# A change to a kernel

A Trainium2 kernel in raw Bass. Each change is traced through the code before it is run; then its result is given, and at the end why.

## The inputs

From the reference program:

~~~python
kernel_name = 'mk_macaron_d2_jaxref_r8_3252b5'
~~~

The reference program's inputs, by name, type and shape:

~~~text
L0_attn_x: float32 [16, 256, 128]
L0_attn_w_qkv: float32 [384, 128]
L0_attn_w_gated: float32 [128, 128]
L0_attn_w_proj: float32 [128, 128]
L0_attn_gn_weight: float32 [128]
L0_attn_gn_bias: float32 [128]
L0_ffn_rW1: float32 [128, 512]
L0_ffn_rb1: float32 [512]
L0_ffn_rW2: float32 [512, 512]
L0_ffn_rb2: float32 [512]
L0_ffn_rW3: float32 [512, 8]
L0_ffn_rb3: float32 [8]
L0_ffn_eW1: float32 [8, 128, 512]
L0_ffn_eb1: float32 [8, 512]
L0_ffn_eW2: float32 [8, 512, 128]
L0_ffn_eb2: float32 [8, 128]
L1_attn_w_qkv: float32 [384, 128]
L1_attn_w_proj: float32 [128, 128]
L1_attn_b_proj: float32 [128]
L1_ffn_wq: float32 [128, 128]
L1_ffn_wk: float32 [128, 128]
L1_ffn_wv: float32 [128, 128]
L1_ffn_wp: float32 [128, 128]
L1_ffn_wo: float32 [128, 128]
L1_ffn_ln1_g: float32 [128]
L1_ffn_ln1_b: float32 [128]
L1_ffn_ln2_g: float32 [128]
L1_ffn_ln2_b: float32 [128]
L1_ffn_sel_w: float32 [128, 32]
L1_ffn_keys: float32 [32, 128, 128]
L1_ffn_values: float32 [32, 128, 128]
~~~

## The kernel

This version passes the check below. Parts that the changes do not touch are left out, as marked.

~~~python
from contextlib import ExitStack
import numpy as np
import concourse.bass as bass
from concourse import mybir
F32 = mybir.dt.float32
F32R = mybir.dt.float32r
BF16 = mybir.dt.bfloat16
U32 = mybir.dt.uint32
I32 = mybir.dt.int32
ALU = mybir.AluOpType
ACT = mybir.ActivationFunctionType
AX = mybir.AxisListType
P = 128
B, T, C = 16, 256, 128
TT = T // P
H, HD = 16, 8
# ... lines 17 to 19 left out
E1, TOPK = 32, 4
SORTS, FILL = 2, 8
# ... lines 22 to 25 left out
BEFORE = B // SORTS
# ... lines 27 to 33 left out
class Ring:
    def __init__(self, psum, filled, emptied, per, banks):
        self.psum, self.filled, self.emptied, self.per, self.banks = psum, filled, emptied, per, banks
    def nth(self, item, k):
        return item[0] * self.per + k + 1
    def bank(self, item, k):
        return self.psum[:, (item[1] * self.per + k) % self.banks, :]
    def done(self, item, k):
        return self.nth(item, k) + self.banks
class Pool_:
# ... lines 44 to 50 left out
    def sb(self, name, shape, dt=F32):
        return self.ctx.enter_context(self.nc.sbuf_tensor(f"{self.tag}_{name}", shape, dt))
    def ps(self, name, shape, dt=F32):
        return self.ctx.enter_context(self.nc.psum_tensor(f"{self.tag}_{name}", shape, dt))
    def sem(self, name):
        self.sems.append(self.nc.alloc_semaphore(f"{self.tag}_{name}"))
        return self.sems[-1]
# ... lines 58 to 61 left out
def before(item, n=1):
# ... lines 63 to 65 left out
def routed_ffn(nc, tag, x_sb, k, w):
    G, GT, NB = B // 2, 4, 4
    S = E0 * CAP
# ... lines 69 to 74 left out
    with ExitStack() as ctx:
# ... lines 76 to 79 left out
        xt = a.sb("xt", [P, W])
# ... lines 81 to 98 left out
        orders = {"ra": [], "rv": [], "ea": [], "ev": []}
# ... lines 100 to 135 left out
        def ring(name):
            taken = a.sem(f"{name}_taken")
            names = {item for item, _ in orders[name]}
            return Bench(a.ps(name, [P, 2, 512]), a.sem(f"{name}_filled"), {item: taken for item in names}, orders[name])
        ra, rv, ea, ev = ring("ra"), ring("rv"), ring("ea"), ring("ev")
        ra_taken, rv_taken, ea_taken, ev_taken = ra.emptied["x"], rv.emptied["h1"], ea.emptied["slots"], ev.emptied["slots"]
        (ln_stats, ln_aggr, ln_veps, ln_rstd, xn_ready, top_ready, lg_ready, ex_ready, den_step, sc_ready, best_step,
         mask_step, off_ready, d_ready, g_ready, padded, xt_ready, h1_ready, zeroed, ks_zeroed) = [a.sem(n) for n in (
             "ln_stats ln_aggr ln_veps ln_rstd xn_ready top_ready lg_ready ex_ready den_step sc_ready best_step "
             "mask_step off_ready d_ready g_ready padded xt_ready h1_ready zeroed ks_zeroed").split()]
        zero, zero_set, zero_in = a.sb("zero", [P, FILL * C]), a.sem("zero_set"), a.sem("zero_in")
# ... lines 147 to 162 left out
        def _(pe):
# ... lines 164 to 234 left out
            def count(g):
# ... lines 236 to 584 left out
                nc.vector.tensor_tensor(pos[:, :, :], rv.bank("count", g)[:, 0:GT * E0].rearrange("p (t e) -> p t e", t=GT),
                                        off[:, :, :], ALU.add).then_inc(rv_taken, 1)
# ... lines 587 to 774 left out
class Desk:
    def __init__(self, psum, filled, emptied, fills, banks):
        self.psum, self.filled, self.emptied, self.banks = psum, filled, emptied, banks
# ... lines 778 to 787 left out
    def nth(self, it, name):
        return self._place(it, name)[0] + 1
    def bank(self, it, name):
        return self.psum[:, self._place(it, name)[1] % self.banks, :]
    def done(self, it, name):
        return self.nth(it, name) + self.banks
# ... lines 794 to 829 left out
class Bench:
    def __init__(self, psum, filled, emptied, order, banks=2):
        self.psum, self.filled, self.emptied, self.order, self.banks = psum, filled, emptied, order, banks
# ... lines 833 to 836 left out
    def bank(self, name, i):
        return self.psum[:, self.place[name, i] % self.banks, :]
    def full(self, eng, name, i):
        eng.wait_ge(self.filled, self.place[name, i] + 1)
    def done(self, eng, name, i):
        eng.wait_ge(self.emptied[name], self.turn[name, i])
# ... lines 843 to 845 left out
def retention(nc, tag, x_sb, k, io):
# ... lines 847 to 849 left out
    with ExitStack() as ctx:
# ... lines 851 to 856 left out
        xn, xt = a.sb("xn", [P, TT, C]), a.sb("xt", [P, T])
        qp, kp = a.sb("qp", [P, 2, T]), a.sb("kp", [P, 2, T])
        qk, rest = a.sb("qk", [P, 2, T]), a.sb("rest", [P, 2, T])
# ... lines 860 to 876 left out
        desk_taken, desk_turned = a.sem("desk_taken"), a.sem("desk_turned")
        emptied = {name: desk_taken for name in ("xt", "o", "gm", "v", "gv", "g")}
        emptied.update(q=desk_turned, k=desk_turned)
        desk = Bench(a.ps("desk", [P, 2, 512]), a.sem("desk_filled"), emptied, order)
        (loaded, vm_zero, ln_stats, ln_aggr, ln_veps, ln_rstd, xn_ready, q_ready, k_ready, part0, rest0,
         part1, parts_ready, bounced, stacked, sd_filled, so_filled, masked, copied, av_done, y_stats, y_aggr, dm_ready,
         qv_ready, y_veps, y_rstd, ga_ready, nb_ready, yn_ready, gated_ready, x_done, gnw_ready) = [a.sem(n) for n in (
# ... lines 884 to 893 left out
        def _(sp):
            for dst, src in ((w0[:, :, :], io["w0"].rearrange("p (n c) -> p n c", c=C)), (rope[:, :, :], io["rope"]),
                             (group[:, :], io["group"]), (gnw[:, 0:1], io["gnw"]), (causal[:, :], io["causal"]),
                             (gnb[:, :], io["gnb"]), (wp[:, :], io["w0p"])):
                sp.dma_start(dst, src).then_inc(loaded, 16)
            for i in range(B):
# ... lines 900 to 907 left out
                for u, dst in enumerate((qs, ks)):
                    sp.dma_start(dst[0:USED, par, :, :].rearrange("s h t -> s (h t)"),
                                 scratch[par, u].rearrange("n (d h) t -> (n d) (h t)", h=H)).then_inc(stacked, 16)
# ... lines 911 to 1026 left out
        def _(act):
# ... lines 1028 to 1035 left out
            def small(s, n):
# ... lines 1037 to 1043 left out
                if i is not None:
# ... lines 1045 to 1049 left out
                    copy(parts[:, par, 0, :, :], qk[:, :, :]).then_inc(part0, 1)
# ... lines 1051 to 1186 left out
        def _(pool):
# ... lines 1188 to 1200 left out
            def small(s, n):
# ... lines 1202 to 1230 left out
                if i is not None:
# ... lines 1232 to 1235 left out
                    nc.gpsimd.tensor_tensor(qk[:, 0, :], qp[:, 0, :], qp[:, 1, :], ALU.add).then_inc(q_ready, 1)
                i = at(s, n, 14)
                if i is not None:
                    desk.done(pool, "k", i)
                    nc.gpsimd.tensor_tensor(qk[:, 1, :], kp[:, 0, :], kp[:, 1, :], ALU.add).then_inc(k_ready, 1)
# ... lines 1241 to 1247 left out
def positions_weights(nc, a, io, w):
    w.selw, w.ln = a.sb("selw", [P, E1]), a.sb("ln", [P, 4])
    w.ws = a.sb("ws", [ROWS, 2, H, C], BF16)
    w.small_loaded, w.small_count = a.sem("small_loaded"), 32
    w.wp_loaded, w.wp_split, w.wp_bounced, w.ws_stacked, w.ws_zeroed = [a.sem(n) for n in (
        "wp_loaded", "wp_split", "wp_bounced", "ws_stacked", "ws_zeroed")]
    scratch = nc.dram_tensor("wp_scratch", (6, P, C), BF16, kind="Internal").ap()
    def load(sp):
        sp.dma_start(w.wp[:, :, :], io["wp"]).then_inc(w.wp_loaded, 16)
        sp.dma_start(w.selw[:, :], io["selw"]).then_inc(w.small_loaded, 16)
        sp.dma_start(w.ln[:, :], io["ln"]).then_inc(w.small_loaded, 16)
# ... lines 1259 to 1281 left out
def relative_ffn(nc, tag, x_sb, k, w, io, ahead=None, then=None, out=None):
    with ExitStack() as ctx:
        opening = Opening(nc, Pool_(nc, ctx, f"{tag}o"), k, w, io)
# ... lines 1285 to 1291 left out
class Forerun:
    COUNT = 2
    QK, REST = (14, 27), (17, 29)
    def __init__(self, nc, a, tag, x_sb, k, io, room):
        self.nc, self.k, self.io = nc, k, io
# ... lines 1297 to 1307 left out
        self.xn, self.xt = part(T).rearrange("p (t c) -> p t c", c=C), part(T)
        self.qk, self.rest = [part(2 * T).rearrange("p (u t) -> p u t", t=T) for _ in range(2)]
        self.parts = part(3 * T).bitcast(BF16).rearrange("p (n u t) -> p n u t", n=3, t=T)
        self.scratch = nc.dram_tensor(f"{tag}_scratch", (2, 2, 6, P, T), BF16, kind="Internal").ap()
        (self.loaded, self.wq_scaled, self.ln_stats, self.ln_aggr, self.ln_veps, self.ln_rstd, self.xn_ready, self.filled, self.taken,
         self.rest0, self.part1, self.parts_ready, self.bounced, self.stacked) = [a.sem(n) for n in (
# ... lines 1314 to 1322 left out
    def read(self, sp, i):
        sp.wait_ge(self.bounced, (i + 1) * BOUNCED)
        for u, dst in enumerate((self.k.qs, self.k.ks)):
            sp.dma_start(dst[0:USED, i, :, :].rearrange("s h t -> s (h t)"),
                         self.scratch[i % 2, u].rearrange("n (d h) t -> (n d) (h t)", h=H)).then_inc(self.stacked, 16)
# ... lines 1328 to 1355 left out
    def scalar(self, act, e, bank):
        nc = self.nc
        for i in range(self.COUNT):
# ... lines 1359 to 1364 left out
            if e == self.QK[i]:
# ... lines 1366 to 1370 left out
                nc.scalar.activation(self.qk[:, :, :].rearrange("p u t -> p (u t)"), bank, ACT.Copy).then_inc(self.taken, 1)
# ... lines 1372 to 1415 left out
def plain_attention(nc, tag, x_sb, k, io, begun, lead, room):
# ... lines 1417 to 1423 left out
    with ExitStack() as ctx:
# ... lines 1425 to 1427 left out
        xn, xt = a.sb("xn", [P, TT, C]), a.sb("xt", [P, T])
        qk, rest = a.sb("qk", [P, 2, T]), a.sb("rest", [P, 2, T])
# ... lines 1430 to 1440 left out
        y_sb, rz, yn, ynt = a.sb("y_sb", [P, 2, T]), a.sb("rz", [P, 2, 2 * QUAD, 2]), a.sb("yn", [P, TT, C]), a.sb("ynt", [P, T])
# ... lines 1442 to 1449 left out
        desk_taken, yn_ready = a.sem("desk_taken"), a.sem("yn_ready")
        emptied = {name: desk_taken for name in ("m0", "m1", "xt", "v", "qk", "yb", "o", "lxt", "lqk", "lv")}
        emptied["yt"] = yn_ready
        desk = Bench(a.ps("desk", [P, 2, 512]), a.sem("desk_filled"), emptied, order)
# ... lines 1454 to 1456 left out
        (loaded, picked, vm_zero, vm_ready, ones_set, ones_copied, third_clear, sr_filled, nm_ready, split, mf_clear, st_filled, pr_ready, av_done, y_copied,
         rz_ready, bias_added, x_done) = [a.sem(n) for n in (
             "loaded picked vm_zero vm_ready ones_set ones_copied third_clear sr_filled nm_ready split mf_clear st_filled pr_ready av_done y_copied "
             "rz_ready bias_added x_done").split()]
        moved = [a.sem(f"moved{n}") for n in range(2)]
# ... lines 1462 to 1476 left out
        def _(sp):
# ... lines 1478 to 1493 left out
            for s in range(MADE, B + 3):
# ... lines 1495 to 1498 left out
                if MADE <= s < B:
# ... lines 1500 to 1506 left out
                    for u, dst in enumerate((queries(s), keys(s))):
                        sp.dma_start(dst[0:USED, :, :].rearrange("s h t -> s (h t)"),
                                     scratch[s % 2, u].rearrange("n (d h) t -> (n d) (h t)", h=H)).then_inc(stacked, 16)
# ... lines 1510 to 1661 left out
        def _(act):
# ... lines 1663 to 1683 left out
            def small(s, n):
# ... lines 1685 to 1715 left out
                if i is not None:
# ... lines 1717 to 1722 left out
                    copy(qk[:, :, :].rearrange("p u t -> p (u t)"), desk.bank("qk", i)).then_inc(desk_taken, 1)
# ... lines 1724 to 1916 left out
class Lead:
    def __init__(self, nc, a, tag, x_sb, k, w, io):
        self.nc, self.k, self.w, self.io = nc, k, w, io
# ... lines 1920 to 1922 left out
        self.src = a.sb("src", [P, B, TT, C])
# ... lines 1924 to 1926 left out
        self.xn, self.xt = a.sb("xn", [P, TT, C]), a.sb("xt", [P, T])
        self.qk, self.rest = a.sb("qk", [P, 2, T]), a.sb("rest", [P, 2, T])
# ... lines 1929 to 1931 left out
        (self.loaded, self.wq_scaled, self.vm_zero, self.pe_split, self.ln_stats, self.ln_aggr, self.ln_veps, self.ln_rstd,
         self.ln_minus, self.ln_shift, self.src_ready, self.xn_ready, self.rest1, self.part2, self.parts_ready, self.bounced, self.stacked, self.passed) = [
             a.sem(n) for n in (
# ... lines 1935 to 1940 left out
        io = self.io
# ... lines 1942 to 1951 left out
    def read(self, sp, i):
        sp.wait_ge(self.bounced, (i + 1) * BOUNCED)
        for u, dst in enumerate((self.k.qs, self.k.ks)):
            sp.dma_start(dst[0:USED, self.buffer(i), :, :].rearrange("s h t -> s (h t)"),
                         self.scratch[i % 2, u].rearrange("n (d h) t -> (n d) (h t)", h=H)).then_inc(self.stacked, 16)
# ... lines 1957 to 1994 left out
    def normal_tokens(self, act, i):
        act.wait_ge(self.ln_shift, i + 1)
        for t in range(TT):
            self.nc.scalar.activation(self.src[:, i, t, :], self.x_b[:, i, t, :], ACT.Identity, scale=self.rstd[:, 0, t:t + 1],
# ... lines 1999 to 2020 left out
    def take_tokens(self, act, i, bank):
        if i == 0:
            act.wait_ge(self.w.small_loaded, self.w.small_count)
        return self.nc.scalar.activation(self.xt[:, :], bank[:, 0:T], ACT.Identity, scale=self.w.ln[:, 0:1], bias=self.w.ln[:, 1:2])
    def take_heads(self, act, i, bank):
# ... lines 2026 to 2029 left out
        self.nc.scalar.activation(self.qk[:, :, :].rearrange("p u t -> p (u t)"), bank, ACT.Copy)
# ... lines 2031 to 2038 left out
    def rest_of_heads(self, eng, i):
        eng.tensor_tensor(self.rest[:, :, :], self.qk[:, :, :], self.parts[:, i % 2, 0, :, :], ALU.subtract)\
# ... lines 2041 to 2043 left out
        self.nc.scalar.activation(self.parts[:, i % 2, 1, :, :], self.rest[:, :, :], ACT.Copy).then_inc(self.part2, 1)
    def third_part(self, eng, i):
        eng.wait_ge(self.part2, i + 1)
# ... lines 2047 to 2053 stand in the diff
        self.nc, self.k, self.w, self.io, self.a = nc, k, w, io, a
        self.kv = a.sb("kv", [P, 2, E1, P])
        self.x2, self.x2s = a.sb("x2", [P, self.X2B, TT, C]), a.sb("x2s", [P, T])
        self.s1, self.nb = a.sb("s1", [P, TT, C]), a.sb("nb", [P, TT])
        self.stats, self.mv = a.sb("stats", [P, TT, 6]), a.sb("mv", [P, TT, 2])
        self.veps, self.rstd = a.sb("veps", [P, TT]), a.sb("rstd", [P, TT])
        self.sel, self.best = a.sb("sel", [P, TT, E1]), a.sb("best", [P, TT, 8])
        self.half = a.sb("half", [P, B * TT, TOPK])
        self.index, self.number = a.sb("index", [P, TT, 8], U32), a.sb("number", [P, TT, TOPK])
        self.one = a.sb("one", [P, TT, TOPK, E1])
        self.mask, self.sums = a.sb("mask", [P, TT, E1], BF16), a.sb("sums", [P, SORTS, E1], BF16)
        self.place, self.at = a.sb("place", [P, TT, E1]), a.sb("at", [P, TT, TOPK])
        self.row = a.sb("row", [P, B * TT, TOPK], U32)
        self.over, self.count = a.sb("over", [E1, SHARE // P]), a.sb("count", [E1, 1])
# ... lines 2068 to 2071 left out
        (self.s1_stats, self.s1_aggr, self.s1_veps, self.s1_rstd, self.s1_minus, self.s1_shift, self.x2_ready, self.gate_step,
         self.mask_ready, self.counted, self.sums_ready, self.place_step, self.row_ready, self.table_step, self.table_turn,
         self.table_ready, self.fetched) = [a.sem(n) for n in (
             "s1_stats s1_aggr s1_veps s1_rstd s1_minus s1_shift x2_ready gate_step mask_ready counted sums_ready place_step row_ready "
             "table_step table_turn table_ready fetched").split()]
        self.sent = [a.sem(f"sent{n}") for n in range(self.X2B)]
# ... lines 2078 to 2092 left out
    def normal(self, act, i):
        act.wait_ge(self.s1_shift, i + 1)
        if i >= self.X2B:
            act.wait_ge(self.sent[i % self.X2B], i // self.X2B * self.DISPATCHED)
        for t in range(TT):
            self.nc.scalar.activation(self.x2[:, i % self.X2B, t, :], self.s1[:, t, :], ACT.Identity, scale=self.rstd[:, t:t + 1],
                                      bias=self.nb[:, t:t + 1]).then_inc(self.x2_ready, 1)
    def turn_tokens(self, pe, i, bank):
        pe.wait_ge(self.x2_ready, i * TT + TT)
        for t in range(TT):
            mm = self.nc.tensor.transpose(bank[:, t * P:(t + 1) * P], self.x2[:, i % self.X2B, t, :], self.k.ident)
# ... lines 2104 to 2115 left out
    def gate_sum(self, dve, i):
        self.nc.vector.tensor_scalar(self.sel[:, :, :], self.sel[:, :, :], 1.0, None, ALU.add).then_inc(self.gate_step, 1)
    def gate_inverse(self, dve, i):
        dve.wait_ge(self.gate_step, i * self.STEPS + 1)
        self.nc.vector.reciprocal(self.sel[:, :, :], self.sel[:, :, :]).then_inc(self.gate_step, 1)
    def gate_best(self, dve, i):
# ... lines 2122 to 2126 left out
    def gate_index(self, dve, i):
# ... lines 2128 to 2132 left out
    def gate_number(self, dve, i):
        dve.wait_ge(self.gate_step, i * self.STEPS + 4)
        self.nc.vector.tensor_scalar(self.half[:, i * TT:(i + 1) * TT, :], self.best[:, :, 0:TOPK], 0.5, None, ALU.mult)
        self.nc.vector.tensor_copy(self.number[:, :, :], self.index[:, :, 0:TOPK]).then_inc(self.gate_step, 1)
    def gate_one(self, dve, i):
# ... lines 2138 to 2144 left out
    def gate_mask(self, dve, i):
# ... lines 2146 to 2151 left out
    def count_tokens(self, pe, i, bank):
        nc, k, sort = self.nc, self.k, i // BEFORE
        pe.wait_ge(self.gate_step, (i + 1) * self.STEPS)
        if i:
            pe.wait_ge(self.sums_ready, i)
        for t in range(TT):
            out = bank[:, t * E1:(t + 1) * E1]
            if i % BEFORE:
                nc.tensor.matmul(out, k.ones_bf, self.sums[:, sort, :], start=True, stop=False)
            if t:
                nc.tensor.matmul(out, k.ones_bf, self.mask[:, 0, :], start=(i % BEFORE == 0), stop=False)
            mm = nc.tensor.matmul(out, k.tri_bf, self.mask[:, t, :], start=(i % BEFORE == 0 and t == 0), stop=True)
        return mm
    def place_tokens(self, dve, i, bank):
        return self.nc.vector.tensor_tensor(self.place[:, :, :], bank[:, 0:TT * E1].rearrange("p (t e) -> p t e", t=TT),
                                            self.k.offset.unsqueeze(1).to_broadcast([P, TT, E1]), ALU.add)
    def sum_masks(self, dve, i):
# ... lines 2169 to 2173 left out
        dve.wait_ge(self.place_step, i - i // BEFORE)
        nc.vector.tensor_tensor(self.sums[:, sort, :], self.sums[:, sort, :], self.mask[:, 0, :], ALU.add).then_inc(self.sums_ready, 1)
    def place_chosen(self, dve, i):
# ... lines 2177 to 2180 left out
    def place_sum(self, dve, i):
# ... lines 2182 to 2184 left out
    def place_row(self, dve, i):
# ... lines 2186 to 2188 left out
    def send(self, pool, i, n):
        if n == 0:
            pool.wait_ge(self.row_ready, i + 1)
            pool.wait_ge(self.x2_ready, (i + 1) * TT)
        t, c = divmod(n, TOPK)
        self.nc.gpsimd.indirect_dma_start(self.w.slots, bass.IndirectOffsetOnAxis(ap=self.row[:, i * TT + t, c:c + 1], axis=0),
                                          self.x2[:, i % self.X2B, t, :], None).then_inc(self.sent[i % self.X2B], 16)
    def sort_counts(self, pe, sort, bank):
        pe.wait_ge(self.sums_ready, (sort + 1) * BEFORE)
# ... lines 2198 to 2203 left out
    def sort_tiles(self, dve, sort):
        self.nc.vector.tensor_reduce(self.count[:, :], self.over[:, :], AX.X, ALU.add).then_inc(self.table_step, 1)
    def sort_spread(self, dve, sort):
        dve.wait_ge(self.table_step, 4 * sort + 1)
        self.nc.vector.tensor_copy(self.spread[:, :], self.count[:, :].to_broadcast([E1, P])).then_inc(self.table_step, 1)
# ... lines 2209 to 2231 left out
def relative_attention(nc, tag, x_sb, k, io, w, opening, lead=None):
    x_b = x_sb[:, :, :].rearrange("p (b t) c -> p b t c", t=TT)
    NR, RRS, AHEAD, RAW = 16, 8, 5, 4
    SB, TURN = 2, 2
    VALUES = TURN + 5
    with ExitStack() as ctx:
        a = Pool_(nc, ctx, tag)
        led, lead = lead is not None, lead or Lead(nc, a, f"{tag}l", x_sb, k, w, io)
        xt, src, vm, yn, turn, pe_hi, pe_lo, wo = (lead.xt, lead.src, lead.vm, lead.yn, lead.turn, lead.pe_hi, lead.pe_lo, lead.wo)
        stacked, vm_zero, pe_split = lead.stacked, lead.vm_zero, lead.pe_split
        qs, ks = k.qs, k.ks
        nm = a.sb("nm", [P, SB, 2])
        zs = a.sb("zs", [P, 2, TT, H])
# ... lines 2245 to 2251 stand in the diff
        sr = Ring(a.ps("sr", [P, SB, 512]), a.sem("sr_filled"), a.sem("sr_emptied"), NR, SB)
        tr = [Ring(a.ps(f"tr{e}", [P, 1, 512]), a.sem(f"tr{e}_filled"), a.sem(f"tr{e}_emptied"), NR // 2, 1)
# ... lines 2254 to 2261 stand in the diff
        s1_stats, s1_aggr, s1_shift, x2_ready = opening.s1_stats, opening.s1_aggr, opening.s1_shift, opening.x2_ready
        block = ctx.enter_context(nc.Block())
        attend, finish, prep, new = Pipeline.attend, Pipeline.finish, Pipeline.prepare, Pipeline.start
        START = 2 if led else 0
# ... lines 2266 to 2268 left out
                return (attend(it), n - TURN)
            return (finish(it), NR - TURN + n)
        def relating(it, n, ahead=AHEAD):
            if n + ahead < NR:
# ... lines 2273 to 2287 stand in the diff
            if led:
                for n in range(NR):
                    ahead((1, 1), n)
# ... lines 2291 to 2293 left out
        def _(sp):
            if not led:
                lead.load(sp)
            for i in range(1 if led else 0, B):
                lead.write(sp, i)
                if i >= 2:
                    sp.wait_ge(sr.filled, (i - 1) * H)
# ... lines 2301 to 2306 left out
        def _(pe):
            if led:
                pe.sem_inc(desk.filled, MADE)
            def fill(it, name):
                pe.wait_ge(desk.emptied, desk.nth(it, name))
                return desk.bank(it, name)
            def relate(b, hs):
                if hs == 0:
                    pe.wait_ge(stacked, b[0] * LANDED + LANDED)
                pe.wait_ge(ur.emptied, ur.nth(b, hs))
# ... lines 2317 to 2322 left out
            def scores(b, n):
                r, jj, t = n // QUAD, n // 2 % 2, n % 2
                pe.wait_ge(sr.emptied, sr.nth(b, n))
# ... lines 2326 to 2337 left out
            def turn_round(b, n):
                ring = tr[n % 2]
                pe.wait_ge(ring.emptied, ring.nth(b, n // 2))
# ... lines 2341 to 2359 left out
            def small(it, n):
                b, e = new(it), finish(it)
                if n == 3 and e:
                    pe.wait_ge(rz8_ready, e[0] + 1)
                    out = fill(it, "rz")
# ... lines 2365 to 2368 left out
                if n == VALUES - 3 and prep(it):
                    lead.project_values(pe, prep(it)[0], fill(it, "v")).then_inc(desk.filled, 1)
                if n == VALUES - 1 and e:
                    out = fill(it, "o")
                    pe.wait_ge(yn_ready, e[0] + 1)
                    for t in range(TT):
                        mm = nc.tensor.matmul(out[:, t * P:(t + 1) * P], yn[:, t * P:(t + 1) * P], wo[:, :],
                                              start=True, stop=True)
                    mm.then_inc(desk.filled, 1)
                if n == AT["xt"] and b:
# ... lines 2379 to 2391 stand in the diff
                        opening.sort_counts(pe, 0, ur.psum[:, 0, :]).then_inc(table_filled, 1)
                    if n == 5:
                        opening.sort_ends(pe, 0, ur.psum[:, 1, :]).then_inc(table_filled, 1)
                    if n == 12:
                        pe.wait_ge(table_taken, 1)
                        opening.sort_turn(pe, 0, ur.psum[:, 0, :]).then_inc(table_filled, 1)
# ... lines 2398 to 2421 left out
        def take_turned(eng, b, n, copy):
            r, jj, t = n // QUAD, n // 2 % 2, n % 2
            ring = tr[t]
            eng.wait_ge(ring.filled, ring.nth(b, n // 2))
            if n % QUAD < 2 and (r >= 2 or later_than(b, 1)):
                eng.wait_ge(av_done, b[0] * QUAD + r - 1)
# ... lines 2428 to 2430 left out
        def _(act):
# ... lines 2432 to 2436 left out
            def taken(it, name):
                act.wait_ge(desk.filled, desk.nth(it, name))
# ... lines 2439 to 2451 left out
            def small(it, n):
# ... lines 2453 to 2465 left out
                if n == AT["ln"] + 2 and b:
                    lead.normal_twice(act, b[0])
                if n == AT["src"] and b:
# ... lines 2469 to 2471 left out
                if n == AT["xt"] and b:
                    lead.take_tokens(act, b[0], taken(it, "xt")).then_inc(desk.emptied, 1)
                if n == AT["qk"] and b:
                    lead.take_heads(act, b[0], taken(it, "qk")).then_inc(desk.emptied, 1)
                if n == AT["x2t"] and e and kept(e):
                    opening.take_tokens(act, e[0], taken(it, "x2t")).then_inc(desk.emptied, 1)
                if n == AT["sel"] and e and kept(e):
                    opening.take_selection(act, e[0], taken(it, "sel")).then_inc(desk.emptied, 1)
            def round_terms(b, hs):
                act.wait_ge(rr_ready, b[0] * H + hs + 1)
                if hs % 2 == 0 and (hs >= RRS or later_than(b, 1)):
                    act.wait_ge(sr.filled, b[0] * NR + hs + 2 - RRS)
                nc.scalar.activation(rr_hi[:, hs % RRS, :], rr[:, hs % RAW, :], ACT.Copy).then_inc(rr_hi_ready, 1)
# ... lines 2485 to 2500 left out
        def _(dve):
            dve.sem_inc(tr[0].emptied, 1)
            dve.sem_inc(ur.emptied, 2)
            def maxima(b, n):
                dve.wait_ge(sr.filled, sr.nth(b, n))
                nc.vector.tensor_reduce(nm[:, n % SB, :], sr.bank(b, n).rearrange("p (x s) -> p x s", x=2), AX.X,
                                        ALU.max, negate=True).then_inc(nm_ready, 1)
            def rotate(b, hs):
                dve.wait_ge(ur.filled, ur.nth(b, hs))
                if hs >= 2 or later_than(b, 1):
# ... lines 2511 to 2520 stand in the diff
                    dve.wait_ge(desk.emptied, desk.done(it, "qk"))
                    lead.rest_of_heads(nc.vector, b[0])
                if p and n == 0 and led and p[0] == 1:
                    lead.rest_of_heads(nc.vector, 1)
                if p and n == 1:
# ... lines 2526 to 2536 stand in the diff
                    GATES[n](dve, it[0] - 4)
                if it[0] == B + 2:
                    if n == 1:
                        dve.wait_ge(table_filled, 1)
                        opening.sort_over(dve, 0, ur.psum[:, 0, :]).then_inc(table_taken, 1)
# ... lines 2542 to 2546 left out
                    if n == 7:
                        dve.wait_ge(table_filled, 2)
                        opening.sort_passed(dve, 0, ur.psum[:, 1, :]).then_inc(table_taken, 1)
# ... lines 2550 to 2554 left out
                    if n == 14:
                        dve.wait_ge(table_filled, 3)
                        opening.sort_table(dve, 0, ur.psum[:, 0, :]).then_inc(opening.table_ready, 1)
                if e:
                    i, par = e
                    if n == 1:
                        dve.wait_ge(sr.emptied, sr.done(e, NR - 1))
                        nc.vector.reciprocal(rz[:, :, :], zs[:, par, :, :]).then_inc(rz_ready, 1)
                        dve.wait_ge(rz_ready, i + 1)
                        nc.vector.tensor_copy(rz8[:, :, :, :], rz[:, :, :].unsqueeze(3).to_broadcast([P, TT, H, HD]))\
                            .then_inc(rz8_ready, 1)
                    if n == VALUES - 3:
                        dve.wait_ge(av_done, (i + 1) * QUAD)
                        dve.wait_ge(desk.emptied, desk.done(it, "rz"))
                        nc.vector.tensor_tensor(yn[:, :], y_ps[:, 0:T], rzb[:, :], ALU.mult).then_inc(yn_ready, 1)
                    if n == 7:
                        dve.wait_ge(desk.filled, desk.nth(it, "o"))
                        if i:
                            dve.wait_ge(x2_ready, i * TT)
                        nc.vector.tensor_tensor(s1[:, :, :].rearrange("p t c -> p (t c)"), desk.bank(it, "o")[:, 0:T],
                                                src[:, i, :, :].rearrange("p t c -> p (t c)"), ALU.add).then_inc(desk.emptied, 1)
# ... lines 2576 to 2588 left out
                    if n == 15 and kept(e):
                        dve.wait_ge(desk.emptied, desk.done(it, "sel"))
                        opening.gate_sum(dve, i)
                if b:
                    if n == AT["ln"]:
# ... lines 2594 to 2598 left out
                        lead.clear(dve)
            def rotated(it, n):
                b, hs = relating(it, n)
                if b is not None:
# ... lines 2603 to 2609 stand in the diff
            def step(it):
                for n in range(NR):
                    rotated(it, n)
                    rest_of_fourth(it, n)
# ... lines 2614 to 2622 left out
        def _(pool):
            def add_forms(b, hs):
                if hs >= RAW:
                    lows(pool, b, hs - RAW)
                elif later_than(b, 1):
                    lows(pool, before(b), H + hs - RAW)
                pool.wait_ge(ur.emptied, ur.done(b, hs))
                nc.gpsimd.tensor_tensor(rr[:, hs % RAW, :], tmp[:, hs % 2, 0, :], tmp[:, hs % 2, 1, :], ALU.add)\
                    .then_inc(rr_ready, 1)
            def rest_of_terms(b, hs):
                pool.wait_ge(rr_hi_ready, b[0] * H + hs + 1)
                nc.gpsimd.tensor_tensor(rr_lo[:, hs % RRS, :], rr[:, hs % RAW, :], rr_hi[:, hs % RRS, :], ALU.subtract)\
                    .then_inc(rr_lo_ready, 1)
            def small(it, n):
# ... lines 2637 to 2644 stand in the diff
            def shared(it, n):
                b, hs = relating(it, n)
# ... lines 2647 to 2653 stand in the diff
                    shared(it, n)
                    small(it, n)
            pool.wait_ge(k.loaded, k.loaded_count)
            run(step, shared)
def mixture(nc, tag, x_sb, k, w, opening, then=None, out=None):
    PER, AHEAD, GB = TILES // QUARTET, 5, 8
    ROUNDS = SORTS * PER
    XB, YB, W = 4, 4, QUARTET * P
    LATE, SPLIT, LAG = B - 1, 3, 4
    NT = B * TT
    with ExitStack() as ctx:
        a = Pool_(nc, ctx, tag)
        a.sems, opening.a.sems = opening.a.sems, []
        xr, y = a.sb("xr", [P, XB, QUARTET, C]), a.sb("y", [P, YB, QUARTET, C])
        xt, h, ht = a.sb("xt", [P, 2, W]), a.sb("h", [P, 2, W]), a.sb("ht", [P, 2, W])
        back = a.sb("back", [P, GB, TOPK, C])
        x_ps, h_ps, t_ps, y_ps = [a.ps(n, [P, 512]) for n in ("x_ps", "h_ps", "t_ps", "y_ps")]
        side, first = a.ps("side", [P, 512]), a.ps("first", [P, 512])
        (x_turned, xt_ready, h_made, h_ready, h_turned, ht_ready, y_made, y_ready, side_filled, side_taken, mixed, stored) = [a.sem(n) for n in (
            "x_turned xt_ready h_made h_ready h_turned ht_ready y_made y_ready side_filled side_taken mixed stored").split()]
        x_in = [a.sem(f"x_in{n}") for n in range(XB)]
        y_out = [a.sem(f"y_out{n}") for n in range(YB)]
        fetched = [a.sem(f"fetched{n}") for n in range(GB)]
        block = ctx.enter_context(nc.Block())
# ... lines 2678 to 2686 stand in the diff
            eng.load(held, opening.table[0:1, sort, part * P + q * QUARTET:part * P + (q + 1) * QUARTET])
            last = SORTS * REGION - P if part == 0 else (E1 - 1) * P
            return [eng.snap(reg, donate=True, min_val=0, max_val=last) for reg in held]
        @block.sync
        def _(sp):
            rows = {}
            def load(r):
# ... lines 2694 to 2707 stand in the diff
                for n in range(QUARTET):
                    sp.dma_start(xr[:, r % XB, n, :], w.slots[bass.ds(rows[r][n], P), :]).then_inc(x_in[r % XB], 16)
            def store(r):
                sp.wait_ge(y_ready, r + 1)
# ... lines 2712 to 2725 left out
            if out is not None:
                for g in range(NT // QUARTET):
                    sp.wait_ge(mixed, (g + 1) * QUARTET * TOPK)
# ... lines 2729 to 2732 left out
        def _(pe):
# ... lines 2734 to 2764 left out
            def late(r):
                if r in LATE_PE:
                    n, fill = LATE_PE[r]
                    if n > 1:
                        pe.wait_ge(side_taken, n - 1)
                    fill().then_inc(side_filled, 1)
            LATE_PE = {1: (TURN, lambda: opening.turn_tokens(pe, LATE, side[:, :])),
# ... lines 2772 to 2795 left out
        def _(act):
            def take_x(r):
# ... lines 2798 to 2800 left out
                nc.scalar.activation(xt[:, r % 2, :], x_ps[:, :], ACT.Identity, scale=w.ln[:, 2:3], bias=w.ln[:, 3:4]).then_inc(xt_ready, 1)
# ... lines 2802 to 2807 left out
            for r in range(ROUNDS + LAG):
# ... lines 2809 to 2812 left out
                if r == 1:
                    act.wait_ge(side_filled, TURN)
                    opening.take_tokens(act, LATE, side[:, :]).then_inc(side_taken, 1)
                if r == 4:
                    act.wait_ge(side_filled, SELECT)
                    opening.take_selection(act, LATE, side[:, :]).then_inc(side_taken, 1)
# ... lines 2819 to 2822 left out
        def _(dve):
# ... lines 2824 to 2838 left out
            def mix(i):
                for c in range(TOPK):
                    for t in range(TT):
                        n = i * TT + t
                        if c == 0:
                            dve.wait_ge(fetched[n % GB], 16 * TOPK * (n // GB + 1))
                        if c:
                            dve.wait_ge(mixed, i * TT * TOPK + (c - 1) * TT + t + 1)
# ... lines 2847 to 2851 left out
            def late(r):
# ... lines 2853 to 2859 left out
                if r == 4:
                    dve.wait_ge(side_taken, SELECT)
                    opening.gate_sum(dve, LATE)
                steps = {5: (opening.gate_inverse, opening.gate_best), 6: (opening.gate_index, opening.gate_number),
                         7: (opening.gate_one, opening.gate_mask)}
                for step in steps.get(r, ()):
                    step(dve, LATE)
                if r == 9:
                    side_step(LAST_COUNT, opening.place_tokens, LATE)
                    dve.wait_ge(side_taken, LAST_COUNT)
                    opening.place_chosen(dve, LATE)
                    opening.sum_masks(dve, LATE)
                    opening.place_sum(dve, LATE)
                    opening.place_row(dve, LATE)
# ... lines 2874 to 2896 left out
            if then is not None:
                for e in range(E1):
                    if e == 0:
                        dve.wait_ge(mixed, then.COUNT * TT * TOPK)
# ... lines 2901 to 2904 left out
        def _(pool):
            def fetch(n):
                if n >= GB:
                    pool.wait_ge(mixed, ((n - GB) // TT + 1) * TT * TOPK)
                for c in range(TOPK):
# ... lines 2910 to 2917 stand in the diff
                    pool.wait_ge(y_out[n], 16 * QUARTET * len(range(n, (sort + 1) * PER, YB)))
                if sort and then is not None:
                    for e in range(E1):
                        then.gpsimd(pool, e)
# ... lines 2922 to 2927 left out
def constants(nc, a, cst):
# ... lines 2929 to 2946 left out
    k.loaded, k.loaded_count = a.sem("loaded"), 6
    k.x_first, k.x_rest = a.sem("x_first"), a.sem("x_rest")
    k.qs, k.ks = a.sb("qs", [P, 2, H, T], BF16), a.sb("ks", [KROWS, 2, H, T], BF16)
    return k
def load_x(nc, k, x, x_sb, w):
    with ExitStack() as ctx:
        a = Pool_(nc, ctx, "load")
        table_in = a.sem("table_in")
        x_t, first = x.rearrange("b (t p) c -> p (b t) c", p=P), 4
        def load_rest(sp):
            sp.dma_start(x_sb[:, first:, :], x_t[:, first:, :]).then_inc(k.x_rest, 16)
# ... lines 2958 to 2960 left out
        def _(sp):
            sp.dma_start(k.table[:, :], k.source).then_inc(table_in, 16)
            sp.dma_start(x_sb[:, 0:first, :], x_t[:, 0:first, :]).then_inc(k.x_first, 16)
# ... lines 2964 to 2973 left out
def layer0_weights(nc, a, io, w):
# ... lines 2975 to 2977 left out
    w.rw3_in, w.rw3, w.rw3_ready = a.sb("rw3_in", [P, KH, E0]), a.sb("rw3", [P, KH, 32]), a.sem("rw3_ready")
# ... lines 2979 to 2985 left out
    w.router_hi_ready, w.router_lo_ready = a.sem("router_hi_ready"), a.sem("router_lo_ready")
    w.layer1_loaded, w.layer1_count = a.sem("layer1_loaded"), 16 * 2
    w.router_loaded, w.router_count = a.sem("router_loaded"), 16 * 4
    w.experts_loaded, w.experts_count = a.sem("experts_loaded"), 16 * 4
    def load_layer1(sp):
        for dst, src in ((w.rw1, io["rW1"]), (w.rb1[:, :], io["rb1"])):
            sp.dma_start(dst, src).then_inc(w.layer1_loaded, 16)
        sp.dma_start(w.rw2, io["rW2"]).then_inc(w.router_loaded, 16)
    def load_router(sp):
        for dst, src in ((w.rb2[:, :], io["rb2"]), (w.rw3_in[:, :, :], io["rW3"]),
                         (w.rb3[:, :], io["rb3"].partition_broadcast(P))):
            sp.dma_start(dst, src).then_inc(w.router_loaded, 16)
    def load(sp):
        for dst, src in ((w.ew1[:, :, :], io["eW1"]), (w.eb1[:, :, :], io["eb1"]), (w.eb2[:, :], io["eb2"]),
                         (w.ew2[:, :, :, :], io["eW2"])):
            sp.dma_start(dst, src).then_inc(w.experts_loaded, 16)
# ... lines 3002 to 3005 left out
def program(nc, io, stages=(1, 2, 3, 4, 5, 6)):
    with ExitStack() as ctx:
        a = Pool_(nc, ctx, "all")
        x_sb = a.sb("x", [P, B * TT, C])
# ... lines 3010 to 3014 left out
        with ExitStack() as layer:
            layer0_weights(nc, Pool_(nc, layer, "l0"), io, w)
            load_x(nc, k, io["x"], x_sb, w)
            if 1 in stages:
                routed_ffn(nc, "f1", x_sb, k, w)
                w.load, w.cleared = None, 1
            if 2 in stages:
                retention(nc, "r2", x_sb, k, io)
            if 3 in stages:
# ... lines 3024 to 3030 stand in the diff
def shape_tables():
    i = np.arange(P)
    cst = np.concatenate([np.eye(P), (i[:, None] < i[None, :]).astype(float), np.tile(np.arange(CAP), (P, 1)),
                          np.tile(np.arange(E0), (P, 1)), np.tile(np.arange(E1), (P, 1)),
# ... lines 3035 to 3044 left out
    gamma = (1.0 - 2.0 ** (-5.0 - np.arange(H)))[None, :, None, None]
    power = (np.arange(T) - T // 2)[None, None, None, :]
    rope = np.repeat(rope.transpose(2, 0, 1), H, 0).reshape(HD, H, 4, T)
    rope = np.concatenate([rope[:, :, 0:2] * gamma ** power * HD ** -0.5, rope[:, :, 2:4] * gamma ** -power], 2).reshape(P, 4, T)
    causal = (i[:, None] <= i[None, :]).astype(float)
    group = np.kron(np.eye(H), np.full((HD, HD), 1.0 / HD))
# ... lines 3051 to 3055 left out
    return {"cst": f(cst), "rope": f(rope), "causal": f(causal), "group": f(group), "pe": f(pe), "turn": f(turn), "pick": f(i[:, None] % (H // 2) == np.arange(H // 2)[None, :])}
def layouts(v):
    v = {n: np.asarray(a) for n, a in v.items()}
    swap = np.arange(C) ^ 1
    dh = np.arange(C).reshape(H, HD).T.reshape(-1)
# ... lines 3061 to 3064 left out
    out = {
# ... lines 3066 to 3079 left out
        "ln": np.stack([v["L1_ffn_ln1_g"], v["L1_ffn_ln1_b"], v["L1_ffn_ln2_g"], v["L1_ffn_ln2_b"]], 1),
# ... lines 3081 to 3088 left out
    arrays, io = {}, {}
    for name, a in {**layouts(inputs), **shape_tables()}.items():
        arrays[f"in_{name}"] = np.ascontiguousarray(a)
        io[name] = nc.dram_tensor(f"in_{name}", a.shape, mybir.dt.from_np(a.dtype), kind="ExternalInput").ap()
# ... lines 3093 to 3095 left out
~~~

## The check

Each version is built for the chip and then run in the instruction-level simulator with its race detector on. The run must end, and the outputs must be finite and agree with the reference within bounds. A version can fail by a data race, a semaphore race, a deadlock, NaN or inf, wrong values, a read of memory that it has not written, or a refusal by the build. The simulator fills memory that was never written with NaN and refuses most reads of bytes that still belong to an earlier tile.

## Change 1, to the kernel above

~~~diff
--- before.py
+++ after.py
@@ -2047,7 +2047,7 @@
         eng.tensor_tensor(self.parts[:, i % 2, 2, :, :], self.rest[:, :, :], self.parts[:, i % 2, 1, :, :],
                                      ALU.subtract).then_inc(self.parts_ready, 1)
 class Opening:
-    X2B = 3
+    X2B = 4
     STEPS = 7
     DISPATCHED = 16 * TT * TOPK
     def __init__(self, nc, a, k, w, io):
@@ -2245,7 +2245,8 @@
         pr = a.sb("pr", [P, 4, 2, T])
         pts = a.sb("pts", [P, 2, TT, QUAD, T])
         rz, rz8, rzb = a.sb("rz", [P, TT, H]), a.sb("rz8", [P, TT, H, HD]), a.sb("rzb", [P, T])
-        tmp, rr = a.sb("tmp", [P, 2, 2, T]), a.sb("rr", [P, RAW, T])
+        tmp = w.room[:, 0:2 * 2 * TT, :].rearrange("p (n u t) c -> p n u (t c)", n=2, u=2)
+        rr = a.sb("rr", [P, RAW, T])
         rr_hi, rr_lo = a.sb("rr_hi", [P, RRS, T], F32R), a.sb("rr_lo", [P, RRS, T], F32R)
         s1, stats3, mv3 = opening.s1, opening.stats, opening.mv
         table_filled, table_taken = a.sem("table_filled"), a.sem("table_taken")
@@ -2254,8 +2255,10 @@
               for e in range(2)]
         y_ps = a.ps("y", [P, 512])
         desk = Desk(a.ps("desk", [P, 1, 512]), a.sem("desk_filled"), a.sem("desk_emptied"),
-                    [("count", 5), ("rz", 3), ("v", 1), ("o", 3), ("xt", 0), ("qk", 0), ("x2t", 3), ("sel", 3)], 1)
-        AT = {"xt": 8, "qk": 10, "x2t": 12, "sel": 14, "src": 11, "ln": 2}
+                    [("rz", 3), ("v", 1), ("o", 3), ("xt", 0), ("qk", 0), ("x2t", 3), ("sel", 3)], 1)
+        aside = desk.psum[:, 0, 512 - TT * E1:512]
+        count_filled, count_taken = a.sem("count_filled"), a.sem("count_taken")
+        AT = {"xt": 8, "qk": 10, "x2t": 12, "sel": 14, "src": 11, "ln": 3}
         ur = Ring(a.ps("ur", [P, 2, 512]), a.sem("ur_filled"), a.sem("ur_emptied"), H, 2)
         nm_ready, av_done, rz_ready, rz8_ready, yn_ready, rr_ready, rr_hi_ready, rr_lo_ready, rr_lo_fourth = [a.sem(n) for n in (
             "nm_ready av_done rz_ready rz8_ready yn_ready rr_ready rr_hi_ready rr_lo_ready rr_lo_fourth").split()]
@@ -2273,15 +2276,15 @@
                 return (attend(it), n + ahead)
             return (prep(it), n + ahead - NR)
         def acts(n):
-            return n % 4 != 2
+            return n % 4 != 2 or n == 2
         def later_than(b, first):
             return not isinstance(b[0], int) or b[0] >= first
         def kept(e):
             return e[0] < B - 1
         def lows(eng, b, hs):
-            eng.wait_ge(rr_lo_ready, b[0] * (H - H // 4) + hs + 1 - (hs + 1) // 4)
-            if b[0] or hs >= 3:
-                eng.wait_ge(rr_lo_fourth, b[0] * (H // 4) + (hs + 1) // 4)
+            eng.wait_ge(rr_lo_ready, b[0] * (H - H // 4) + hs + 1 - (hs + 3) // 4)
+            if b[0] or hs >= 1:
+                eng.wait_ge(rr_lo_fourth, b[0] * (H // 4) + (hs + 3) // 4)
         def placed(it):
             return it[0] - 5 if 0 <= it[0] - 5 < B - 2 else None
         def run(step, ahead):
@@ -2379,13 +2382,16 @@
                     pe.wait_ge(lead.xn_ready, b[0] * TT + TT)
                     lead.turn_tokens(pe, b[0], fill(it, "xt")).then_inc(desk.filled, 1)
                 if n == AT["qk"] and b:
+                    if placed(it) is not None:
+                        pe.wait_ge(count_taken, placed(it) + 1)
                     lead.project_heads(pe, b[0], fill(it, "qk")).then_inc(desk.filled, 1)
                 if n == AT["x2t"] and e and kept(e):
                     opening.turn_tokens(pe, e[0], fill(it, "x2t")).then_inc(desk.filled, 1)
                 if n == AT["sel"] and e and kept(e):
                     opening.select(pe, fill(it, "sel")).then_inc(desk.filled, 1)
                 if n == 1 and placed(it) is not None:
-                    opening.count_tokens(pe, placed(it), fill(it, "count")).then_inc(desk.filled, 1)
+                    pe.wait_ge(desk.emptied, desk.nth(it, "rz"))
+                    opening.count_tokens(pe, placed(it), aside).then_inc(count_filled, 1)
                 if it[0] == B + 2:
                     if n == 0:
                         pe.wait_ge(ur.emptied, 2 + B * H)
@@ -2511,10 +2517,10 @@
                     dve.wait_ge(rr_ready, b[0] * H + hs - 1)
                 nc.vector.tensor_tensor(tmp[:, hs % 2, :, :], ur.bank(b, hs).rearrange("p (u t) -> p u t", u=2),
                                         turn[:, :, :], ALU.mult).then_inc(ur.emptied, 1)
-            GATES = {3: opening.gate_inverse, 4: opening.gate_best, 6: opening.gate_index, 8: opening.gate_number, 11: opening.gate_one,
-                     13: opening.gate_mask}
-            PLACES = {3: opening.place_chosen, 4: opening.sum_masks, 5: opening.place_sum,
-                      6: opening.place_row}
+            GATES = {5: opening.gate_inverse, 6: opening.gate_best, 9: opening.gate_index, 10: opening.gate_number, 12: opening.gate_one,
+                     14: opening.gate_mask}
+            PLACES = {6: opening.place_chosen, 9: opening.sum_masks, 10: opening.place_sum,
+                      11: opening.place_row}
             def small(it, n):
                 b, p, e = new(it), prep(it), finish(it)
                 if b and n == 13:
@@ -2526,11 +2532,11 @@
                     lead.third_part(nc.vector, p[0])
                 i = placed(it)
                 if i is not None:
-                    if n == 2:
-                        dve.wait_ge(desk.filled, desk.nth(it, "count"))
-                        opening.place_tokens(dve, i, desk.bank(it, "count")).then_inc(desk.emptied, 1)
-                    if n == 3:
-                        dve.wait_ge(desk.emptied, desk.done(it, "count"))
+                    if n == 5:
+                        dve.wait_ge(count_filled, i + 1)
+                        opening.place_tokens(dve, i, aside).then_inc(count_taken, 1)
+                    if n == 6:
+                        dve.wait_ge(count_taken, i + 1)
                     if n in PLACES:
                         PLACES[n](dve, i)
                 if n in GATES and 0 <= it[0] - 4 < B - 1:
@@ -2603,7 +2609,7 @@
                     rotate(b, hs)
             def rest_of_fourth(it, n):
                 b, hs = relating(it, n, AHEAD - 2)
-                if b is not None and hs % 4 == 3:
+                if b is not None and hs % 4 == 1:
                     dve.wait_ge(rr_hi_ready, b[0] * H + hs + 1)
                     nc.vector.tensor_tensor(rr_lo[:, hs % RRS, :], rr[:, hs % RAW, :], rr_hi[:, hs % RRS, :], ALU.subtract)\
                         .then_inc(rr_lo_fourth, 1)
@@ -2637,8 +2643,10 @@
                 b, p, e = new(it), prep(it), finish(it)
                 if e and n == 7 and kept(e):
                     opening.root(pool, e[0])
-                if placed(it) is not None and n >= 8:
-                    opening.send(pool, placed(it), n - 8)
+                if n in (12, 14) and placed(it) is not None:
+                    opening.send(pool, placed(it), (n - 12) // 2)
+                if n in range(0, 12, 2) and 0 <= it[0] - 6 < B - 3:
+                    opening.send(pool, it[0] - 6, n // 2 + 2)
                 if b:
                     if n == AT["ln"]:
                         lead.root(pool, b[0])
@@ -2647,7 +2655,7 @@
                 if b is not None:
                     add_forms(b, hs)
                 b, hs = relating(it, n, AHEAD - 2)
-                if b is not None and hs % 4 != 3:
+                if b is not None and hs % 4 != 1:
                     rest_of_terms(b, hs)
             def step(it):
                 for n in range(NR):
@@ -2678,9 +2686,9 @@
         MIXED = [PER + 9 + 4 * i for i in range(4)]
         TURN, COUNT, SELECT, LAST_COUNT, COUNTS, ENDS, TABLE = range(1, 8)
         x_t = x_sb[:, :, :]
-        def all_sent(eng):
+        def all_sent(eng, batches):
             for n in range(opening.X2B):
-                eng.wait_ge(opening.sent[n], len(range(n, B, opening.X2B)) * opening.DISPATCHED)
+                eng.wait_ge(opening.sent[n], len(range(n, batches, opening.X2B)) * opening.DISPATCHED)
         def registers(eng, name, r, part):
             held = [eng.alloc_register(f"{tag}_{name}{r}_{n}") for n in range(QUARTET)]
             sort, q = divmod(r, PER)
@@ -2694,14 +2702,9 @@
                 if r % PER == 0:
                     sp.wait_ge(opening.table_ready, r // PER + 1)
                     if r:
-                        all_sent(sp)
+                        all_sent(sp, B)
                     else:
-                        sp.wait_ge(opening.sent[(BEFORE - 1) % opening.X2B],
-                                   len(range((BEFORE - 1) % opening.X2B, BEFORE, opening.X2B)) * opening.DISPATCHED)
-                        sp.wait_ge(opening.sent[(BEFORE - 2) % opening.X2B],
-                                   len(range((BEFORE - 2) % opening.X2B, BEFORE, opening.X2B)) * opening.DISPATCHED)
-                        sp.wait_ge(opening.sent[(BEFORE - 3) % opening.X2B],
-                                   len(range((BEFORE - 3) % opening.X2B, BEFORE, opening.X2B)) * opening.DISPATCHED)
+                        all_sent(sp, BEFORE)
                 rows[r] = registers(sp, "row", r, 0)
                 if r >= XB:
                     sp.wait_ge(x_turned, r - XB + 1)
@@ -2910,8 +2913,8 @@
                     nc.gpsimd.indirect_dma_start(back[:, n % GB, c, :], None, w.slots,
                                                  bass.IndirectOffsetOnAxis(ap=opening.row[:, n, c:c + 1], axis=0)).then_inc(fetched[n % GB], 16)
             opening.root(pool, LATE)
-            for i in (LATE - 1, LATE):
-                for n in range(TT * TOPK):
+            for i in (LATE - 2, LATE - 1, LATE):
+                for n in range(2 if i == LATE - 2 else 0, TT * TOPK):
                     opening.send(pool, i, n)
             for sort in range(SORTS):
                 for n in range(YB):
@@ -3024,7 +3027,8 @@
                 routed_ffn(nc, "f3", x_sb, k, w)
         with ExitStack() as early:
             b = Pool_(nc, early, "a5b")
-            begun = Forerun(nc, b, "a5b", x_sb, k, io, b.sb("room", [P, 25, P]))
+            w.room = b.sb("room", [P, 25, P])
+            begun = Forerun(nc, b, "a5b", x_sb, k, io, w.room)
             relative_ffn(nc, "f4", x_sb, k, w, io, then=begun)
             relative_ffn(nc, "f6", x_sb, k, w, io, lambda lead, room: plain_attention(nc, "a5", x_sb, k, io, begun, lead, room),
                          out=io["out"])
~~~

### Trace

1. Hunks in order.
- `X2B` 3→4: `x2` slots, the `sent` semaphores and their modulus.
- `tmp` moves from its own tile to `w.room[:, 0:8, :]`; `rr` is unchanged.
- "count" leaves the desk order. `aside` is columns 448..511 of the single desk bank, with new semaphores `count_filled` and `count_taken`. `AT["ln"]` 2→3.
- `acts(2)` becomes true; `lows` counts the fourth at `hs % 4 == 1`.
- PE: `count_tokens` writes `aside`, and qk waits `count_taken`.
- DVE: `GATES` and `PLACES` move, place_tokens goes to n=5, and the fourth is `hs % 4 == 1`.
- Pool: sends are spread over two iterations; its complement is `hs % 4 != 1`.
- Mixture: `all_sent(eng, batches)`, and batch 13's last six sends move there.
- `w.room` is named before `Forerun`.

2. `tmp` shape. `2*2*TT` = 8 rows of 128, split n=2, u=2, t=2, gives [P,2,2,256] fp32, contiguous in (t c). The writer is DVE `rotate`, the reader Pool `add_forms`. Both are SBUF, legal for both engines. Each `tmp[:, hs % 2]` is written before Pool reads it, and reuse still waits `rr_ready >= b*H+hs-1`.

3. Does anything else live in `room` then? `Forerun` cuts its parts from it and runs as `then=begun` in f4's mixture, after f4's attention. In f6 its results are consumed in `plain_attention`, which runs ahead of f6's attention. `w.room` is set before both `relative_ffn` calls. `Forerun.load`'s call site is left out, so an earlier load cannot be judged.

4. Space. `x2` grows TT*C*4 = 1024 bytes; attention loses the 4096 bytes of `tmp`. In the mixture the growth is 1 KiB; the total cannot be formed. PSUM in attention: sr 2, tr 2, y 1, desk 1, ur 2 = 8 banks, unchanged.

5. The fourth. H=16: DVE takes hs 1, 5, 9, 13. Numbers at or below hs: hs=0 → 3//4 = 0; hs=1 → 1; hs=4 → 1; hs=5 → 2; hs=15 → 4. `lows` waits for hs+1 minus that on `rr_lo_ready`, so hs=15 gives 12, equal to H-H//4. The extra wait starts at hs>=1, right for b=0. At trip n, Pool's `add_forms(n+5)` needs lows(n+1), and DVE subtracts hs=n+1 at its trip n-2. No cycle shows. ACT's hi part for hs=0 of the next batch needs, beside `rr_ready`, `sr.filled` only through the tenth score of the current one.

6. `acts(2)`: ACT takes n=2 of `tr[0]`, DVE keeps 6, 10, 14. `tr[0]` has one bank, and PE refills only after `ring.emptied` reaches its count, so increments from either engine stay in turn. The av wait is under `n % QUAD < 2`, so n=2 has none of its own.

7. Sends. DISPATCHED = 16*2*4 = 128. Batch i sends n=0,1 at it=i+5 (trips 12, 14) and n=2..7 at it=i+6 (trips 0..10). Row: `place_row` is at trip 11 of it=i+5, and `send` n=0 waits `row_ready`. Batch 0 finishes issuing at it=6. `normal(4)` at it=7 waits `sent[0] >= 128`, so slot 0 is free and nothing waits on a later send. With X2B=4 there is nearly one iteration to spare.

8. Last trips. At it=18, placed is 13, which sends 0 and 1; it-6 = 12 < 13 sends 2..7. Mixture sends 13 from n=2, then 14 and 15 whole. Total 128 descriptors sets, none missing or doubled. `all_sent(sp, BEFORE)`: four waits at 2*128 = 256. Could batches 8..13 meet them early? `normal(8)`..`normal(11)` each waited 256 on its own slot's semaphore before any such send, so no. At the second sort, each waits 512: slot 1 holds 1, 5, 9, 13.

9. Gates against places in one DVE iteration: places of i at 6, 9, 10, 11; gates of i+1 at 5, 6, 9, 10, 12, 14. `one` is read by place_chosen at 6 and presumably place_sum at 10; gate_one writes at 12. `mask` is read by sum_masks at 9; gate_mask writes at 14. gate_number at 10 now precedes place_row at 11, formerly it followed. Does place_row read `number`? Its body is left out; `place_tokens` already adds `k.offset`, so the expert base is in `place`. The gate chain waits on `gate_step` in the same order, and `gate_sum` of the next batch stays at 15. `count_tokens` at the following trip 1 waits `(i+1)*STEPS`, reached at 14.

10. Desk order. At n=1 PE waits `desk.nth(it, "rz")`, meaning the previous "sel" is emptied. placed exists for it=5..18, where rz exists too. count then writes columns 448..511. Later `start=True` groups clear the bank's bits only, and count's groups are already closed, so its data stay.

11. Who overwrites 448..511 before DVE trip 5? The printed "o" uses 256 columns and xt is read as 0:T; rz and v bodies are left out. qk takes 512, guarded by `pe.wait_ge(count_taken, placed(it) + 1)`. For it=16..18 there is no qk, but x2t (at it=16 and 17; none at 18) follows "o", which DVE empties at trip 7 after place_tokens at 5. DVE's queue is strict FIFO.

12. Same bank, different columns: does PE write while DVE reads `aside`? rz is complete, since DVE trip 4 waits `desk.done(it, "rz")`. v (PE n=4) waits only rz's emptying; o (n=6) waits v and `yn_ready`, given at DVE trip 4. Neither waits `count_taken`. The Trainium skill's page on PSUM says any two engines on one bank × quadrant at once collide, whatever the columns. By bytes they are disjoint; by bank nothing orders them. This is a real exposure, and for the check it turns on whether the race detector compares bytes or banks.

13. Deadlock: PE n=1 needs ACT's sel; DVE n=5 needs PE n=1; PE n=10 needs DVE n=5. All go forward. `AT["ln"]` = 3 puts normal_twice at ACT 5, before PE's xt at 8.

14. Weighing. All counts, slots and last trips agree, and the values follow in every traced place. The riskiest access is DVE's read of `aside` beside v and o; its bytes are kept from qk by the `count_taken` wait, while bank sharing stays unordered. If the detector goes by bank, the failure would be B; on the bytes it is clean. The forecast is a pass, with that reservation.

Verdict before the run: it passes the check (chance of passing: 64 in 100).

### Result

The version failed with a data race.

~~~text
PsumBankConflict: PSUM bank conflict (core 0): DVE READ(f4a_desk) and the earlier PE WRITE(f4a_desk) both use PSUM bank 5, partitions 0-31, and nothing orders them: the earlier instruction is PE instruction #4699 and engine DVE is only synchronized with PE instructions through #4693.
Prior Instruction I-12065 :  PE Matmult out=[dt.float32@f4a_desk_set+128:[[512, 128], [1, 128]]] in=[dt.float32@f4a_wo_set:[[128, 128], [1, 128]], dt.float32@f4a_yn_set+128:[[256, 128], [1, 128]]] start_tensor_calc=True stop_tensor_calc=True tile_size=(128, 128) tile_position=(0, 0)  update:S[f4a_desk_filled]++1
Current Instruction I-20020 : DVE TensorTensor wait:S[f4a_count_filled]>=1 out=[dt.float32@f4o_place_set:[[64, 128], [1, 64]]] in=[dt.float32@f4a_desk_set+448:[[512, 128], [1, 64]], dt.float32@all_table_set+344:[[459, 128], [0, 2], [1, 32]]] op=AluOpType.add  update:S[f4a_count_taken]++1
~~~

## Trying a fix

Step 12 found it. The PE write into `f4a_desk_set+128`, #4699, is the second matmul of "o"; the DVE read at +448 is `place_tokens` on `aside`, ordered only through #4693. The read needs the bank alone, before "rz", "v" and "o".

~~~diff
--- before.py
+++ after.py
@@ -2365,4 +2365,6 @@
                 if n == 3 and e:
                     pe.wait_ge(rz8_ready, e[0] + 1)
+                    if placed(it) is not None:
+                        pe.wait_ge(count_taken, placed(it) + 1)
                     out = fill(it, "rz")
                     for t in range(TT):
@@ -2383,6 +2385,4 @@
                     lead.turn_tokens(pe, b[0], fill(it, "xt")).then_inc(desk.filled, 1)
                 if n == AT["qk"] and b:
-                    if placed(it) is not None:
-                        pe.wait_ge(count_taken, placed(it) + 1)
                     lead.project_heads(pe, b[0], fill(it, "qk")).then_inc(desk.filled, 1)
                 if n == AT["x2t"] and e and kept(e):
@@ -2533,5 +2533,5 @@
                 i = placed(it)
                 if i is not None:
-                    if n == 5:
+                    if n == 2:
                         dve.wait_ge(count_filled, i + 1)
                         opening.place_tokens(dve, i, aside).then_inc(count_taken, 1)
~~~

PE writes `aside` at trip 1 after the previous "sel" is emptied, DVE reads it at trip 2, and PE fills "rz" at trip 3 only after `count_taken`. Every later desk access follows through that chain, so the qk wait is no longer needed. The trips are those of the kernel before the change, so a deadlock is unlikely and space is unchanged. The remaining risk is a hidden fault in the moved gates, sends, `room` or the larger `x2`. Chance of passing: 77 in 100.

The patched version passed the check.

The pass confirms that the read of `aside` now has the bank to itself: `rz` waits for `count_taken`, and "v" and "o" follow through the desk's turns. The patched version was not run on a chip. This cures the fault. It gives up the read at trip 5, after "rz" has used the bank, and keeps `aside` and its two semaphores. Putting "count" back in the desk's order would also do.

## Why change 1 failed

The rule is in the Trainium skill's PSUM page: two engines must not use one bank and quadrant at once, whatever the columns. That page measures a TensorE write against a VectorE read there as a collision error with mostly wrong reads, so a run on the chip can read wrong data whenever the two overlap in time.

Before the change, `("count", 5)` in the desk's order protected these lines: `place_tokens` incremented `desk.emptied`, for which the `fill` of "rz" waits.

The trace in hindsight. Step 12 found the real fault: "Neither waits `count_taken`. So v or o can be written in the desk bank during the read." Of these two writes only that of "o" can be: at trip 5 DVE's `maxima` waits `sr.filled` for scores 5, which PE issues after "v". Step 12 also cited the bank rule. Step 14 then set it aside with "on the bytes it is clean" and forecast a pass, with a reservation about how the detector compares. The cited page makes disjoint columns of one bank and quadrant collide, so the access was a fault on the chip however the detector compares. The message shows that the detector goes by banks.

Step 11 asked only who overwrites columns 448..511, so it accepted `pe.wait_ge(count_taken, placed(it) + 1)` at qk as the guard. That wait protects the bytes, but it comes after "v" and "o" have used the bank. The patched version moves the same wait to "rz", the first writer after the count. For it=16..18 the step leaned on DVE's emptying of "o" at trip 7, which orders only what follows "o".

Recounted, the fourth's arithmetic in step 5, the `sent` totals of 256 and 512 in step 8, and the 1024-byte growth of `x2` in step 4 hold.

To carry over. When a PSUM result is moved out of a bank's turn order into spare columns of that same bank, check its write and its read each against every access that another engine makes to the bank, because the ordering must hold per bank and quadrant and not per column.
